# A change to a kernel

A Trainium2 kernel in raw Bass. Each change is traced through the code before it is run; then its result is given, and at the end why.

## The inputs

From the reference program:

~~~python
kernel_name = 'mk_prb_d2_jaxref_r8_2f1d19'
~~~

The reference program's inputs, by name, type and shape:

~~~text
L0_attn_x: float32 [8, 512, 128]
L0_attn_Wq: float32 [128, 128]
L0_attn_bq: float32 [128]
L0_attn_Wk: float32 [2, 128, 128]
L0_attn_bk: float32 [2, 128]
L0_attn_Wv: float32 [2, 128, 128]
L0_attn_bv: float32 [2, 128]
L0_attn_Wo: float32 [128, 128]
L0_attn_bo: float32 [128]
L0_attn_ln_g: float32 [128]
L0_attn_ln_b: float32 [128]
L0_ffn_router_w: float32 [8, 128]
L0_ffn_router_b: float32 [8]
L0_ffn_expert_w: float32 [8, 128, 128]
L0_ffn_expert_b: float32 [8, 128]
L1_attn_wq: float32 [128, 128]
L1_attn_wk: float32 [128, 128]
L1_attn_wv: float32 [128, 128]
L1_attn_wgq: float32 [128, 64]
L1_attn_wgk: float32 [128, 64]
L1_attn_wgv: float32 [128, 64]
L1_attn_r_out_w: float32 [64, 128]
L1_attn_gate_local_w: float32 [16, 8]
L1_attn_gate_remote_w: float32 [16, 8]
L1_attn_w_out: float32 [128, 128]
L1_ffn_gate_w: float32 [8, 128]
L1_ffn_w1: float32 [8, 128, 512]
L1_ffn_b1: float32 [8, 512]
L1_ffn_w2: float32 [8, 512, 128]
L1_ffn_b2: float32 [8, 128]
~~~

## The kernel

This version passes the check below. Parts that the changes do not touch are left out, as marked.

~~~python
from contextlib import ExitStack
import concourse.bass as bass
from concourse import mybir
F32 = mybir.dt.float32
BF16 = mybir.dt.bfloat16
I32 = mybir.dt.int32
ALU = mybir.AluOpType
ACT = mybir.ActivationFunctionType
AX = mybir.AxisListType.X
P = 128
EPS = 1e-5
NEG = -1e30
BAD_ROW = 1 << 20
class Chain:
    def __init__(self, eng, sem):
        self.eng, self.sem, self.n = eng, sem, 0
    def after(self, ins):
        ins.then_inc(self.sem, 1)
        self.n += 1
    def sync(self):
        self.eng.wait_ge(self.sem, self.n)
    def link(self, ins):
        self.after(ins)
        self.sync()
    def restart(self):
        self.sync()
        self.eng.sem_clear(self.sem)
        self.n = 0
def build(nc, d, out, sorted0, sorted1, ydram):
    B, S, C = d["L0_attn_x"].shape
    E = d["L0_ffn_router_w"].shape[0]
    F = d["L1_ffn_w1"].shape[2]
    NK = d["L0_attn_Wk"].shape[0]
    LAT = d["L1_attn_wgq"].shape[1]
    H, LH, HD, W, NL = 16, 8, 8, 32, 64
    T = S // P
    NT = B * T
    FC = F // P
    ROW = C + 2
# ... lines 40 to 42 left out
    NB = S // W
# ... lines 44 to 47 left out
    x_v = d["L0_attn_x"].rearrange("b (t p) c -> p (b t) c", p=P)
# ... lines 49 to 51 left out
    with ctx:
        def sb(name, shape, dt=F32):
            return ctx.enter_context(nc.sbuf_tensor(name, shape, dt))
        def sem(name):
# ... lines 56 to 62 stand in the diff
        mix0 = sb("mix0", [P, 2 * E * C])
        mix0_e = mix0[:, :].rearrange("p (e a c) -> p e a c", e=E, a=2)
        weT, eb_bc = mix0_e[:, :, 0, :], mix0_e[:, :, 1, :]
        pre_row = sb("pre_row", [P, ROW])[:, :]
        ident = sb("ident", [P, P])
        onesb = sb("onesb", [P, 512], BF16)
        lower = sb("lower", [P, P], BF16)
# ... lines 70 to 77 left out
        wqT = sb("wqT", [C, C])
        wkT = sb("wkT", [C, NK * C])
        wvT = sb("wvT", [C, NK, C])
        wog = sb("wog", [C, C])
# ... lines 82 to 95 stand in the diff
        wgq = sb("wgq", [C, LAT])
# ... lines 97 to 114 left out
        gate = sb("gate", [P, 2, NT])
# ... lines 116 to 126 left out
        st_all = sb("st_all", [P, NT, 6])
        mean = sb("mean", [P, NT])
        nq = sb("nq", [P, NT])
        st4 = sb("st4", [P, T, 6])
        mv4 = sb("mv4", [P, T, 2])
        rstd = sb("rstd", [P, NT])
        SPACE = 20620
        arena = sb("arena", [P, SPACE + E * F])
        w1 = arena[:, SPACE:SPACE + E * F].rearrange("p (e f) -> p e f", e=E)
        at, limit = [0], [SPACE]
        def start_views(n=0):
            at[0] = n
        def view(n, parts=P, dt=F32):
            a = arena[0:parts, at[0]:at[0] + n]
            at[0] += n
            assert at[0] <= limit[0], at[0]
            return a if dt == F32 else a.bitcast(dt)
        psum = ctx.enter_context(nc.psum_tensor("psum", [P, 8, 512], F32))
        s_x = sem("s_x")
# ... lines 146 to 152 stand in the diff
        s_chain = sem("s_chain")
# ... lines 154 to 167 stand in the diff
        s_rex = sem("s_rex")
# ... lines 169 to 175 stand in the diff
            eng.sem_inc(s_alone, 1)
# ... lines 177 to 195 stand in the diff
                (raw[:, 5, :], d["L0_attn_Wo"]),
                (raw_r[:, 0, :], d["L0_ffn_router_w"]),
                (raw_r[:, 1, :], d["L1_ffn_gate_w"]),
                (raw_e, d["L0_ffn_expert_w"].rearrange("e o c -> o e c")),
                (raw_b, d["L1_ffn_b1"].rearrange("e (j f) -> (e j) f", f=P)),
# ... lines 201 to 217 stand in the diff
                (wq1[:, :], d["L1_attn_wq"]),
# ... lines 219 to 222 left out
                (wgv[:, :], d["L1_attn_wgv"]),
# ... lines 224 to 231 stand in the diff
            prefill(sorted1, s_pre[1])
        def setup_pool(g):
            ch = Chain(g, s_pool)
# ... lines 235 to 240 stand in the diff
            ch.after(g.memset(row_m[:, :], 1.0))
# ... lines 242 to 278 left out
            g.engine_nop().then_inc(s_const, 1)
        def setup_pe(pe):
# ... lines 281 to 321 stand in the diff
            v.wait_ge(s_const, 3)
            ch.link(v.tensor_reduce(head_m[:, :], block1[:, :].rearrange("p (g h) -> p h g", g=G), AX, ALU.add))
# ... lines 324 to 333 left out
            ch.restart()
        def batch(bt):
# ... lines 336 to 364 stand in the diff
                tiles = [i * 2 * T + t for t in range(2 * T)]
                if layer:
# ... lines 367 to 384 stand in the diff
                ch.link(v.tensor_tensor(rs, rs, rs, ALU.mult))
# ... lines 386 to 413 stand in the diff
            else:
                v.tensor_tensor(lg[:, :, :], src, rb_bc[:, :].unsqueeze(1).to_broadcast([P, NT, E]),
                                ALU.add).then_inc(s_lgu, 1)
# ... lines 417 to 470 stand in the diff
            ch = Chain(v, s_chain)
            nt = NT1 if layer else NT0
            v.wait_ge(s_lgu, layer + 1)
# ... lines 474 to 476 left out
            v.engine_nop().then_inc(s_rt, 1)
# ... lines 478 to 493 left out
            v.engine_nop().then_inc(s_rt, 1)
            v.wait_ge(s_rex, layer + 1)
            ch.link(v.tensor_reduce(den[:, :], ex[:, :, :], AX, ALU.add))
            ch.link(v.reciprocal(gate[:, 0, :], den[:, :]))
            if layer:
                ch.link(v.tensor_tensor(rc[:, :, :], ex[:, :, :], m2[:, :, :], ALU.mult))
# ... lines 500 to 507 stand in the diff
            while step < NT:
# ... lines 509 to 515 left out
            v.engine_nop().then_inc(s_rt, 1)
# ... lines 517 to 543 left out
        def routing_act(act, layer):
            act.wait_ge(s_rt, 3 * layer + 1)
            act.activation(ex[:, :, :], ra[:, :, :], ACT.Exp).then_inc(s_rex, 1)
# ... lines 547 to 557 stand in the diff
                                     in_=xr_all[:, t, :], in_offset=None, bounds_check=dst.shape[0] - 1,
                                     oob_is_err=False).then_inc(s_sc, 16)
# ... lines 560 to 565 left out
        a_uk = view(B * 2 * S)
# ... lines 567 to 580 stand in the diff
        a_bd = view(C)
# ... lines 582 to 598 stand in the diff
        (b_kh, b_g, b_gs, b_gt, b_gts, b_st, b_bd, b_out, b_ve, b_sq, b_rl, b_on, b_oTp, b_oTs, b_wo, b_w, b_xu) = (
            sem(n) for n in ("b_kh b_g b_gs b_gt b_gts b_st b_bd b_out b_ve b_sq b_rl b_on b_oTp b_oTs b_wo "
# ... lines 601 to 605 left out
        g_wl = [sem(f"g_wl{r}") for r in range(2)]
# ... lines 607 to 630 stand in the diff
                sp.wait_ge(g_idr, g - 1)
            sp.dma_start(g_x[g % 2], sorted0.rearrange("(n p) c -> p n c", p=P)[:, 4 * g:4 * g + 4, :]).then_inc(
                g_ld[g % 2], 16)
            if g >= 2:
                sp.wait_ge(g_yr, g)
            for j in range(4):
                e = sp.value_load(expert[0:1, 0, 4 * g + j:4 * g + j + 1], min_val=0, max_val=E - 1)
                sp.dma_start(g_w[g % 2][:, j, :, :].rearrange("p a c -> p (a c)"),
                             mix0_e[:, bass.ds(e, 1), :, :].rearrange("p o a c -> p (o a c)")).then_inc(
                    g_wl[g % 2], 16)
        def before(grp):
# ... lines 642 to 693 left out
                    bounds_check=ydram.shape[0] - 1, oob_is_err=False).then_inc(g_sc[r], 16)
# ... lines 695 to 709 stand in the diff
                pe.wait_ge(a_sqr, b + 1)
# ... lines 711 to 765 left out
        def state_pe(pe, three, two, one, grp):
# ... lines 767 to 785 left out
            if two:
# ... lines 787 to 795 stand in the diff
                group_pe_transposes(pe, grp)
# ... lines 797 to 805 stand in the diff
                pe.wait_ge(b_kh, b + 1)
                for k in range(NK):
# ... lines 808 to 898 left out
        def state_pool(g, three, two, one, grp):
            if three:
# ... lines 901 to 903 left out
                xb = x_all[:, bass.ds(b * T, T), :]
                g.tensor_tensor(xb, xb, a_w.rearrange("p (t c) -> p t c", t=T), ALU.add).then_inc(b_xu, 1)
            if before(grp):
                group_pool(g, before(grp))
# ... lines 908 to 924 stand in the diff
        f_y = [view(C) for _ in range(RING)]
# ... lines 926 to 1052 left out
        def y0_loads(sp):
            for r in range(2):
                sp.wait_ge(g_sc[r], 64 * (NGR // 2))
# ... lines 1056 to 1059 left out
        start_views()
# ... lines 1061 to 1067 stand in the diff
        c_gk = view(LH * NL).rearrange("p (h n) -> p h n", h=LH)
# ... lines 1069 to 1080 left out
        c_xp = view(2 * NL).rearrange("p (b n) -> p b n", b=2)
# ... lines 1082 to 1111 left out
        c_prdy = [sem(f"c_prdy{n}") for n in range(2)]
# ... lines 1113 to 1119 stand in the diff
        def acc(name, bt):
            k = ACC.index(name) % 4
            return psum[:, k, :], c_rdy[k], c_free[k], acc_uses[name, bt[0]] + bt[1] * (2 * len(ACC) // 4)
# ... lines 1123 to 1127 left out
# ... lines 1128 to 1135 stand in the diff
# ... lines 1136 to 1146 left out
# ... lines 1147 to 1160 stand in the diff
            def begin(bank):
                o, rdy, free, n = bank
                pe.wait_ge(free, n)
                return o, rdy
# ... lines 1165 to 1181 stand in the diff
# ... lines 1182 to 1186 left out
                else:
                    w = dict(Q=wq1[:, :], K=wk1[:, :], gl=wgate[:, 0, :, :].rearrange("p h e -> p (h e)"),
                             gr=wgate[:, 1, :, :].rearrange("p h e -> p (h e)"))[name]
                    mm = pe.matmul(o, w, xT, start=True, stop=True)
                mm.then_inc(rdy, 1)
            def scores(u):
                o, rdy = begin(acc(f"S{u}", cur))
# ... lines 1194 to 1378 left out
        def attn1_dve(v, prev, cur, nxt):
            ch = Chain(v, s_chain)
            def bank(x):
                o, rdy, free, n = x
# ... lines 1383 to 1391 stand in the diff
                o, free = bank(pt_bank("GK", cur))
                v.tensor_tensor(c_gk[0:LAT, :, :], o[0:LAT, 0:NL].unsqueeze(1).to_broadcast([LAT, LH, NL]),
                                gk_m[:, 0:LH].unsqueeze(2).to_broadcast([LAT, LH, NL]), ALU.mult).then_inc(free, 1)
                v.wait_ge(free, pt_bank("GK", cur)[3] + 1)
                v.sem_inc(c_gkr, 1)
            def joined():
                o, free = bank(acc("remo", prev))
                v.scalar_tensor_tensor(out=c_cb, in0=c_tr, scalar=1.0, in1=o, op0=ALU.add,
                                       op1=ALU.mult).then_inc(free, 1)
                v.wait_ge(free, acc("remo", prev)[3] + 1)
                v.tensor_tensor(c_cb, c_cb, c_lg, ALU.add).then_inc(c_cbr, 1)
            def onto_stream():
                o, free = bank(acc("out", prev))
                xb = x_all[:, bass.ds(batch(prev) * T, T), :]
# ... lines 1406 to 1465 left out
            ch.restart()
# ... lines 1467 to 1473 stand in the diff
            stage(eng, (B - 1, 0), None, None)
        s_ids = sem("s_ids")
        def ids1(g):
            g.wait_ge(s_sc, 16 * NT * 2)
# ... lines 1478 to 1484 left out
# ... lines 1485 to 1491 stand in the diff
# ... lines 1492 to 1495 left out
            for b in range(B):
# ... lines 1497 to 1499 left out
                sp.dma_start(out_v[:, b * T:(b + 1) * T, :], x_all[:, b * T:(b + 1) * T, :]).then_inc(s_out, 16)
            sp.wait_ge(s_out, 16 * B)
        def last_act(act):
            with act.Fori(0, B // Z) as i:
                for r in range(Z):
                    b = i * Z + r
                    act.wait_ge(z_ld[r], (i + 1) * 32)
                    for t in range(T):
                        ins = act.activation(z_y[r][:, 0, t, :], z_y[r][:, 0, t, :], ACT.Copy,
                                             scale=gate[:, 0, bass.ds(b * T + t, 1)])
                    ins.then_inc(z_s, 1)
        def last_dve(v):
            ch = Chain(v, s_chain)
            with v.Fori(0, B // Z) as i:
                for r in range(Z):
                    b = i * Z + r
                    v.wait_ge(z_ld[r], (i + 1) * 32)
                    for t in range(T):
                        n = b * T + t
                        xt = x_all[:, bass.ds(n, 1), :].rearrange("p a c -> p (a c)")
# ... lines 1520 to 1525 left out
                    xb = x_all[:, bass.ds(b * T, T), :]
                    v.tensor_tensor(xb, xb, z_y[r][:, 0, :, :], ALU.add).then_inc(z_x, 1)
                    ch.restart()
# ... lines 1529 to 1546 stand in the diff
            last_sp(sp)
# ... lines 1548 to 1554 stand in the diff
# ... lines 1555 to 1558 left out
# ... lines 1559 to 1632 stand in the diff
# ... lines 1633 to 1636 left out
def kernel(**inputs):
# ... lines 1638 to 1647 left out
    rows = shape[0] * shape[1]
    experts = inputs["L0_ffn_router_w"].shape[0]
    out = nc.dram_tensor("out_0_dram", shape, F32, kind="ExternalOutput").ap()
    sorted0 = nc.dram_tensor("sorted0", (rows + experts * P, shape[2] + 2), F32, kind="Internal").ap()
# ... lines 1652 to 1656 left out
~~~

## The check

Each version is built for the chip and then run in the instruction-level simulator with its race detector on. The run must end, and the outputs must be finite and agree with the reference within bounds. A version can fail by a data race, a semaphore race, a deadlock, NaN or inf, wrong values, a read of memory that it has not written, or a refusal by the build. The simulator fills memory that was never written with NaN and refuses most reads of bytes that still belong to an earlier tile.

## Change 1, to the kernel above

~~~diff
--- before.py
+++ after.py
@@ -56,7 +56,7 @@
             return ctx.enter_context(nc.semaphore(name))
         x_all = sb("x_all", [P, NT, C])
         xr_all = sb("xr_all", [P, NT, ROW])
-        xnT_all = sb("xnT_all", [C, NT * P])
+        xnT_all = sb("xnT_all", [C, B * (W + S)])
         w2 = sb("w2", [P, E * FC, C])
         b1T = sb("b1T", [P, E * FC])
         b2_bc = sb("b2_bc", [P, E, C])
@@ -82,14 +82,13 @@
         woT = sb("woT", [C, C])
         rwT = sb("rwT", [C, 2, E])
         ones_row = sb("ones_row", [1, P])[:, :]
-        bo_bc = sb("bo_bc", [P, C])
         bv_bc = sb("bv_bc", [P, NK, C])
         rb_bc = sb("rb_bc", [P, E])
         lng = sb("lng", [C, 1])
         lnb = sb("lnb", [C, 1])
         bo_row = sb("bo_row", [1, C])
-        bparts = sb("bparts", [1, 3, 3 * C], BF16)
-        b3 = sb("b3", [P, 3 * C], BF16)
+        bparts = sb("bparts", [3, 3, 4 * C], BF16)
+        b3 = sb("b3", [P, 4 * C], BF16)
         wq1 = sb("wq1", [C, C])
         wk1 = sb("wk1", [C, C])
         wv1 = sb("wv1", [C, C])
@@ -146,7 +145,6 @@
         s_w = sem("s_w")
         s_w2 = sem("s_w2")
         s_w3 = sem("s_w3")
-        s_b3 = sem("s_b3")
         s_const = sem("s_const")
         s_pool = sem("s_pool")
         s_pre = [sem(f"s_pre{n}") for n in range(2)]
@@ -154,14 +152,15 @@
         s_achain = sem("s_achain")
         s_tr = sem("s_tr")
         s_trc = sem("s_trc")
-        s_split = sem("s_split")
+        s_bp = sem("s_bp")
+        s_setv = sem("s_setv")
+        s_seta = sem("s_seta")
         s_phase = sem("s_phase")
         s_xn = sem("s_xn")
         s_tp = sem("s_tp")
         s_xT = sem("s_xT")
         s_lgu = sem("s_lgu")
         s_lg = sem("s_lg")
-        s_cp = sem("s_cp")
         s_stat = sem("s_stat")
         s_root = sem("s_root")
         s_rt = sem("s_rt")
@@ -169,7 +168,6 @@
         s_rps = sem("s_rps")
         s_slot = sem("s_slot")
         s_sc = sem("s_sc")
-        s_bo = sem("s_bo")
         s_out = sem("s_out")
         s_alone = sem("s_alone")
         def alone(eng):
@@ -177,19 +175,24 @@
         def phase_end(eng, n):
             eng.drain().then_inc(s_phase, 1)
             eng.wait_ge(s_phase, 3 * n)
+        def xnT(b, lo=0, hi=S):
+            return xnT_all[:, b * (W + S) + W + lo:b * (W + S) + W + hi]
         start_views()
         raw = view(6 * C).rearrange("p (n c) -> p n c", n=6)
         raw_e = view(E * C).rearrange("p (n c) -> p n c", n=E)
         raw_r = view(2 * C, parts=E).rearrange("p (n c) -> p n c", n=2)
         raw_b = view(P, parts=E * FC)
-        brow = view(3 * C, parts=1)
-        bres = view(3 * C, parts=1)
+        brow = view(4 * C, parts=3)
+        bres = view(4 * C, parts=3)
         N_W = 15
         def load_list(eng, sem_, pairs):
             for dst, src in pairs:
                 eng.dma_start(dst, src).then_inc(sem_, 16)
-        def setup_loads(sp):
-            load_list(sp, s_w, [
+        def x_loads(sp):
+            for b in range(B):
+                sp.dma_start(x_all[:, b * T:(b + 1) * T, :], x_v[:, b * T:(b + 1) * T, :]).then_inc(s_x, 16)
+        def setup_loads(act):
+            load_list(act, s_w, [
                 (raw[:, 0, :], d["L0_attn_Wq"]),
                 (raw[:, 1:3, :], d["L0_attn_Wk"].rearrange("k o c -> o k c")),
                 (raw[:, 3:5, :], d["L0_attn_Wv"].rearrange("k o c -> o k c")),
@@ -201,17 +204,17 @@
                 (lng[:, :], d["L0_attn_ln_g"].rearrange("(c o) -> c o", o=1)),
                 (lnb[:, :], d["L0_attn_ln_b"].rearrange("(c o) -> c o", o=1)),
                 (bo_row[:, :], d["L0_attn_bo"].rearrange("(o c) -> o c", o=1)),
-                (brow[:, 0:C], d["L0_attn_bq"].rearrange("(o c) -> o c", o=1)),
-                (brow[:, C:3 * C], d["L0_attn_bk"].rearrange("(o k) c -> o (k c)", o=1)),
+                (brow[:, 0:C], d["L0_attn_bq"].partition_broadcast(3)),
+                (brow[:, C:3 * C], d["L0_attn_bk"].rearrange("k c -> (k c)").partition_broadcast(3)),
                 (bv_bc[:, :, :], d["L0_attn_bv"].partition_broadcast(P)),
                 (rb_bc[:, :], d["L0_ffn_router_b"].partition_broadcast(P))])
-            for b in range(B):
-                sp.dma_start(x_all[:, b * T:(b + 1) * T, :], x_v[:, b * T:(b + 1) * T, :]).then_inc(s_x, 16)
         N_W2 = 11
         def late_loads(sp):
             def prefill(dst, sem_):
                 v = dst.rearrange("(n p) c -> p n c", p=P)
                 sp.dma_start(v, pre_row.unsqueeze(1).to_broadcast([P, dst.shape[0] // P, ROW])).then_inc(sem_, 16)
+            sp.wait_ge(s_const, 2)
+            prefill(sorted0, s_pre[0])
             load_list(sp, s_w2, [
                 (glr[:, 0, :], d["L1_attn_gate_local_w"].rearrange("h e -> (h e)").partition_broadcast(P)),
                 (glr[:, 1, :], d["L1_attn_gate_remote_w"].rearrange("h e -> (h e)").partition_broadcast(P)),
@@ -224,8 +227,6 @@
                 (rout[:, :], d["L1_attn_r_out_w"]),
                 (wout[:, :], d["L1_attn_w_out"]),
                 (eb_bc, d["L0_ffn_expert_b"].partition_broadcast(P))])
-            sp.wait_ge(s_const, 2)
-            prefill(sorted0, s_pre[0])
             load_list(sp, s_w3, [
                 (w2[:, :, :], d["L1_ffn_w2"].rearrange("e (j f) h -> f (e j) h", f=P)),
                 (b2_bc[:, :, :], d["L1_ffn_b2"].partition_broadcast(P))])
@@ -235,6 +236,8 @@
             ch.after(g.memset(ident[:, :], 0.0))
             ch.after(g.memset(onesb[:, :], 1.0))
             ch.after(g.memset(b3[:, :], 0.0))
+            ch.after(g.memset(ones_row, 1.0))
+            ch.after(g.memset(xnT_all[:, :].rearrange("p (b n) -> p b n", b=B)[:, :, 0:W], 0.0))
             ch.after(g.memset(pre_row, 0.0))
             ch.after(g.memset(block1[:, :], 1.0))
             ch.after(g.memset(bmask[:, :, :], float(S) ** -2))
@@ -281,41 +284,62 @@
             pe.wait_ge(s_const, 2)
             pe.wait_ge(s_w, 16 * N_W)
             for i in range(4):
-                pe.transpose(psum[:, 0, i * C:(i + 1) * C], raw[:, i, :], ident[:, :])
+                pe.transpose(psum[:, 3, i * C:(i + 1) * C], raw[:, i, :], ident[:, :])
             for i in range(2):
-                mm = pe.transpose(psum[:, 1, i * C:(i + 1) * C], raw[:, 4 + i, :], ident[:, :])
+                mm = pe.transpose(psum[:, 4, i * C:(i + 1) * C], raw[:, 4 + i, :], ident[:, :])
             for i in range(2):
-                pe.transpose(psum[:, 1, 2 * C + i * E:2 * C + (i + 1) * E], raw_r[:, i, :], ident[0:E, 0:E])
-            mm = pe.transpose(psum[:, 1, 3 * C:3 * C + E * FC], raw_b, ident[0:E * FC, 0:E * FC])
+                pe.transpose(psum[:, 4, 2 * C + i * E:2 * C + (i + 1) * E], raw_r[:, i, :], ident[0:E, 0:E])
+            mm = pe.transpose(psum[:, 4, 3 * C:3 * C + E * FC], raw_b, ident[0:E * FC, 0:E * FC])
             mm.then_inc(s_tr, 1)
             for e in range(E):
-                mm = pe.transpose(psum[:, 2 + e // 4, (e % 4) * C:(e % 4 + 1) * C], raw_e[:, e, :], ident[:, :])
+                mm = pe.transpose(psum[:, 5 + e // 4, (e % 4) * C:(e % 4 + 1) * C], raw_e[:, e, :], ident[:, :])
             mm.then_inc(s_tr, 1)
-            pe.wait_ge(s_trc, 1)
-            pe.matmul(psum[:, 4, 0:C], lnb[:, 0:1].to_broadcast([C, P]), woT[:, :], start=True, stop=False)
-            pe.wait_ge(s_split, 1)
-            pe.matmul(psum[:, 4, 0:C], ones_row, bo_row[:, :], start=False, stop=True).then_inc(s_tr, 1)
+        def setup_pe_bias(pe):
+            pe.wait_ge(s_seta, 2)
+            pe.matmul(psum[:, 7, 0:C], lnb[:, 0:1].to_broadcast([C, P]), woT[:, :], start=True, stop=False)
+            pe.matmul(psum[:, 7, 0:C], ones_row, bo_row[:, :], start=False, stop=True).then_inc(s_tr, 1)
+        def setup_act(act):
+            act.wait_ge(s_w, 16 * N_W)
+            act.wait_ge(s_tr, 1)
+            act.activation(rwT[:, :, :].rearrange("p a e -> p (a e)"), psum[:, 4, 2 * C:2 * C + 2 * E],
+                           ACT.Copy).then_inc(s_seta, 1)
+            act.activation(woT[:, :], psum[:, 4, C:2 * C], ACT.Copy).then_inc(s_seta, 1)
+            act.activation(wog[:, :], psum[:, 4, C:2 * C], ACT.Copy, scale=lng[:, 0:1]).then_inc(s_seta, 1)
+            act.activation(b1T[:, :], psum[:, 4, 3 * C:3 * C + E * FC], ACT.Copy).then_inc(s_seta, 1)
+            act.wait_ge(s_tr, 2)
+            act.activation(weT, psum[:, 5:7, :].rearrange("p a (b c) -> p (a b) c", c=C), ACT.Copy).then_inc(s_seta, 1)
+        N_SETA = 5
         def setup_dve(v):
-            ch = Chain(v, s_chain)
-            v.memset(ones_row, 1.0).then_inc(s_split, 1)
-            v.wait_ge(s_w, 16 * N_W)
             v.wait_ge(s_tr, 1)
-            ch.after(v.tensor_tensor(wqT[:, :], psum[:, 0, 0:C], ident[:, :], ALU.add))
-            ch.after(v.tensor_tensor(wkT[:, :].rearrange("p (k c) -> p k c", k=NK),
-                                     psum[:, 0, C:3 * C].rearrange("p (k c) -> p k c", k=NK),
-                                     ident[:, :].unsqueeze(1).to_broadcast([P, NK, C]), ALU.add))
-            ch.after(v.tensor_tensor(wvT[:, 0, :], psum[:, 0, 3 * C:4 * C], ident[:, :], ALU.add))
-            ch.after(v.tensor_tensor(wvT[:, 1, :], psum[:, 1, 0:C], ident[:, :], ALU.add))
-            ch.after(v.tensor_copy(rwT[:, :, :].rearrange("p a e -> p (a e)"), psum[:, 1, 2 * C:2 * C + 2 * E]))
-            ch.after(v.tensor_scalar(wog[:, :], psum[:, 1, C:2 * C], lng[:, 0:1], None, ALU.mult))
-            ch.after(v.tensor_copy(b1T[:, :], psum[:, 1, 3 * C:3 * C + E * FC]))
-            v.tensor_copy(woT[:, :], psum[:, 1, C:2 * C]).then_inc(s_trc, 1)
-            ch.sync()
-            v.wait_ge(s_tr, 2)
-            ch.after(v.tensor_copy(weT, psum[:, 2:4, :].rearrange("p a (b c) -> p (a b) c", c=C)))
+            v.tensor_tensor(wqT[:, :], psum[:, 3, 0:C], ident[:, :], ALU.add).then_inc(s_setv, 1)
+            v.tensor_tensor(wkT[:, :].rearrange("p (k c) -> p k c", k=NK),
+                            psum[:, 3, C:3 * C].rearrange("p (k c) -> p k c", k=NK),
+                            ident[:, :].unsqueeze(1).to_broadcast([P, NK, C]), ALU.add).then_inc(s_setv, 1)
+            v.tensor_tensor(wvT[:, 0, :], psum[:, 3, 3 * C:4 * C], ident[:, :], ALU.add).then_inc(s_setv, 1)
+            v.tensor_tensor(wvT[:, 1, :], psum[:, 4, 0:C], ident[:, :], ALU.add).then_inc(s_setv, 1)
             v.wait_ge(s_tr, 3)
-            v.tensor_copy(bo_bc[:, :], psum[:, 4, 0:C]).then_inc(s_bo, 1)
-            ch.restart()
+            v.tensor_copy(brow[:, 3 * C:4 * C], psum[0:3, 7, 0:C]).then_inc(s_setv, 1)
+        N_SETV = 5
+        def biases_pool(g):
+            g.wait_ge(s_w, 16 * N_W)
+            g.wait_ge(s_setv, N_SETV)
+            g.tensor_copy(bparts[:, 0, :], brow).then_inc(s_bp, 1)
+            g.wait_ge(s_bp, 1)
+            g.tensor_tensor(bres, brow, bparts[:, 0, :], ALU.subtract).then_inc(s_bp, 1)
+            g.wait_ge(s_bp, 2)
+            g.tensor_copy(bparts[:, 1, :], bres).then_inc(s_bp, 1)
+            g.wait_ge(s_bp, 3)
+            g.tensor_tensor(bres, bres, bparts[:, 1, :], ALU.subtract).then_inc(s_bp, 1)
+            g.wait_ge(s_bp, 4)
+            g.tensor_copy(bparts[:, 2, :], bres).then_inc(s_bp, 1)
+            g.wait_ge(s_bp, 5)
+            for k in range(3):
+                g.tensor_scalar(bparts[:, k, :], bparts[:, k, :], ident[0:3, k:k + 1], None, ALU.mult).then_inc(s_bp, 1)
+            g.wait_ge(s_bp, 8)
+            g.tensor_tensor(bparts[:, 0, :], bparts[:, 0, :], bparts[:, 1, :], ALU.add).then_inc(s_bp, 1)
+            g.wait_ge(s_bp, 9)
+            g.tensor_tensor(b3[0:3, :], bparts[:, 0, :], bparts[:, 2, :], ALU.add).then_inc(s_bp, 1)
+        N_BP = 10
         def layer1_dve(v):
             ch = Chain(v, s_chain)
             v.wait_ge(s_w2, 16 * N_W2)
@@ -336,29 +360,19 @@
             return bt[0] + bt[1] * 2
         def two_deep(eng, stage):
             stage(eng, None, (0, 0))
-            with eng.Fori(0, B // 2 - 1) as i:
+            for i in range(B // 2 - 1):
                 stage(eng, (0, i), (1, i))
                 stage(eng, (1, i), (2, i))
             stage(eng, (B - 2, 0), (B - 1, 0))
             stage(eng, (B - 1, 0), None)
-        def biases_dve(v):
-            ch = Chain(v, s_chain)
-            ch.link(v.tensor_copy(bparts[:, 0, :], brow[:, :]))
-            ch.link(v.tensor_tensor(bres[:, :], brow[:, :], bparts[:, 0, :], ALU.subtract))
-            ch.link(v.tensor_copy(bparts[:, 1, :], bres[:, :]))
-            ch.link(v.tensor_tensor(bres[:, :], bres[:, :], bparts[:, 1, :], ALU.subtract))
-            v.tensor_copy(bparts[:, 2, :], bres[:, :]).then_inc(s_split, 1)
-            v.wait_ge(s_split, 2)
-            ch.restart()
         start_views(8200)
-        xns = [view(T * C).rearrange("p (t c) -> p t c", t=T) for _ in range(2)]
-        xns_T = [view(T * P) for _ in range(2)]
         yl = [view(T * C).rearrange("p (t c) -> p t c", t=T) for _ in range(2)]
         s_yl = [sem(f"s_yl{r}") for r in range(2)]
         s_yu = sem("s_yu")
-        s_xT2 = sem("s_xT2")
         s_rn = sem("s_rn")
         NP2 = B // 2
+        def flat(a, n):
+            return a[:, n:n + 1, :].rearrange("p a c -> p (a c)")
         def norm_dve(v, layer):
             def statistics(i):
                 ch = Chain(v, s_chain)
@@ -367,18 +381,19 @@
                     for t, n in enumerate(tiles):
                         if t % T == 0:
                             v.wait_ge(s_yl[t // T], 16 * (i + 1))
-                        xt = x_all[:, bass.ds(n, 1), :].rearrange("p a c -> p (a c)")
+                        xt = flat(x_all, n)
                         ch.after(v.scalar_tensor_tensor(out=xt, in0=yl[t // T][:, t % T, :],
-                                                        scalar=gate[:, 0, bass.ds(n, 1)], in1=xt,
+                                                        scalar=gate[:, 0, n:n + 1], in1=xt,
                                                         op0=ALU.mult, op1=ALU.add))
                     ch.sync()
                     v.sem_inc(s_yu, 2)
-                for n in tiles:
-                    xt = x_all[:, bass.ds(n, 1), :].rearrange("p a c -> p (a c)")
-                    ch.after(v.bn_stats(st_all[:, bass.ds(n, 1), :].rearrange("p a c -> p (a c)"), xt))
+                for t, n in enumerate(tiles):
+                    if not layer and t % T == 0:
+                        v.wait_ge(s_x, 16 * (n // T + 1))
+                    ch.after(v.bn_stats(flat(st_all, n), flat(x_all, n)))
                 ch.sync()
-                me, qe, mo, qo = (st_all[:, bass.ds(i * 2 * T, 2 * T), k] for k in (1, 2, 4, 5))
-                m, rs, q = (a[:, bass.ds(i * 2 * T, 2 * T)] for a in (mean, rstd, nq))
+                me, qe, mo, qo = (st_all[:, i * 2 * T:(i + 1) * 2 * T, k] for k in (1, 2, 4, 5))
+                m, rs, q = (a[:, i * 2 * T:(i + 1) * 2 * T] for a in (mean, rstd, nq))
                 ch.after(v.tensor_tensor(m, me, mo, ALU.add))
                 ch.after(v.tensor_tensor(rs, me, mo, ALU.subtract))
                 ch.link(v.tensor_tensor(q, qe, qo, ALU.add))
@@ -386,28 +401,28 @@
                 ch.link(v.scalar_tensor_tensor(out=rs, in0=rs, scalar=C / 4.0, in1=q, op0=ALU.mult, op1=ALU.add))
                 v.tensor_scalar(rs, rs, 1.0 / C, EPS, ALU.mult, ALU.add).then_inc(s_stat, 1)
                 ch.restart()
-            def copies(i):
-                for r in range(2):
-                    b = i * 2 + r
-                    v.wait_ge(s_xn, B * layer + b + 1)
-                    v.tensor_copy(xr_all[:, bass.ds(b * T, T), 0:C], xns[r]).then_inc(s_cp, 1)
-            def scales(i):
+            def rows(i):
                 ch = Chain(v, s_chain)
-                m, rs = (a[:, bass.ds(i * 2 * T, 2 * T)] for a in (mean, rstd))
+                m, rs = (a[:, i * 2 * T:(i + 1) * 2 * T] for a in (mean, rstd))
                 v.wait_ge(s_root, NP2 * layer + i + 1)
                 alone(v)
                 ch.link(v.reciprocal(rs, rs))
-                v.scalar_tensor_tensor(out=m, in0=m, scalar=-0.5, in1=rs, op0=ALU.mult,
-                                       op1=ALU.mult).then_inc(s_rn, 1)
+                ch.link(v.scalar_tensor_tensor(out=m, in0=m, scalar=-0.5, in1=rs, op0=ALU.mult, op1=ALU.mult))
+                for b in (2 * i, 2 * i + 1):
+                    for t in range(T):
+                        n = b * T + t
+                        ins = v.tensor_scalar(xr_all[:, n, 0:C], flat(x_all, n), rstd[:, n:n + 1], mean[:, n:n + 1],
+                                              ALU.mult, ALU.add)
+                    ins.then_inc(s_xn, 1)
                 ch.restart()
             statistics(0)
-            scales(0)
-            with v.Fori(1, NP2) as i:
+            for i in range(1, NP2):
                 statistics(i)
-                copies(i - 1)
-                scales(i)
-            copies(NP2 - 1)
-            v.wait_ge(s_lg, B * (layer + 1) + 2)
+                rows(i - 1)
+                if i == 2 and not layer:
+                    setup_dve(v)
+            rows(NP2 - 1)
+            v.wait_ge(s_lg, B * (layer + 1))
             src = psum[:, 2, 0:NT * E].rearrange("p (t e) -> p t e", t=NT)
             if layer:
                 v.tensor_copy(lg[:, :, :], src).then_inc(s_lgu, 1)
@@ -417,54 +432,39 @@
         def norm_pe(pe, layer):
             def stage(pe, prev, cur):
                 if cur:
-                    r = cur[0] % 2
-                    k = batch(cur) + B * layer
+                    b = batch(cur)
+                    k = b + B * layer
                     pe.wait_ge(s_xn, k + 1)
-                    pe.wait_ge(s_xT2, k + 1)
+                    if k >= 2:
+                        pe.wait_ge(s_xT, k - 1)
                     for t in range(T):
-                        mm = pe.transpose(psum[:, r, t * P:(t + 1) * P], xns[r][:, t, :], ident[:, :])
+                        mm = pe.transpose(psum[:, b % 2, t * P:(t + 1) * P], xr_all[:, b * T + t, 0:C], ident[:, :])
                     mm.then_inc(s_tp, 1)
                 if prev:
-                    r = prev[0] % 2
                     b = batch(prev)
                     pe.wait_ge(s_xT, b + (B * layer + 1))
                     for t in range(T):
-                        mm = pe.matmul(psum[:, 2, bass.ds(b * (T * E) + t * E, E)],
-                                       xns_T[r][:, t * P:(t + 1) * P], rwT[:, layer, :], start=True, stop=True)
+                        mm = pe.matmul(psum[:, 2, b * (T * E) + t * E:b * (T * E) + (t + 1) * E],
+                                       xnT(b, t * P, (t + 1) * P), rwT[:, layer, :], start=True, stop=True)
                     mm.then_inc(s_lg, 1)
             two_deep(pe, stage)
         def norm_act(act, layer):
-            def roots(i):
-                rs = rstd[:, bass.ds(i * 2 * T, 2 * T)]
+            def root(i):
+                rs = rstd[:, i * 2 * T:(i + 1) * 2 * T]
                 act.wait_ge(s_stat, i + (NP2 * layer + 1))
                 act.activation(rs, rs, ACT.Sqrt).then_inc(s_root, 1)
-            def rows(i):
-                act.wait_ge(s_rn, i + (NP2 * layer + 1))
-                for r in range(2):
-                    b = i * 2 + r
-                    k = b + B * layer
-                    act.wait_ge(s_tp, k + 1)
-                    act.wait_ge(s_cp, k + 1)
-                    for t in range(T):
-                        n = bass.ds(b * T + t, 1)
-                        ins = act.activation(xns[r][:, t, :], x_all[:, n, :].rearrange("p a c -> p (a c)"),
-                                             ACT.Identity, bias=mean[:, n], scale=rstd[:, n])
-                    ins.then_inc(s_xn, 1)
             def channels(i):
-                for r in range(2):
-                    b = i * 2 + r
-                    k = b + B * layer
-                    act.wait_ge(s_tp, k + 3)
-                    act.wait_ge(s_lg, k + 1)
-                    act.activation(xns_T[r], psum[:, r, :], ACT.Copy).then_inc(s_xT, 1)
-                    act.activation(xnT_all[:, bass.ds(b * S, S)], psum[:, r, :], ACT.Copy).then_inc(s_xT2, 1)
-            roots(0)
-            with act.Fori(0, NP2 - 1) as i:
-                rows(i)
-                roots(i + 1)
+                for b in (2 * i, 2 * i + 1):
+                    act.wait_ge(s_tp, B * layer + b + 1)
+                    act.activation(xnT(b), psum[:, b % 2, :], ACT.Copy).then_inc(s_xT, 1)
+            root(0)
+            root(1)
+            if not layer:
+                setup_act(act)
+            for i in range(NP2):
+                if i + 2 < NP2:
+                    root(i + 2)
                 channels(i)
-            rows(NP2 - 1)
-            channels(NP2 - 1)
         def bc_e(a):
             return a.unsqueeze(2).to_broadcast([P, NT, E])
         def routing_dve(v, layer):
@@ -500,8 +500,8 @@
                 ch.link(v.tensor_reduce(tie[:, :], rc[:, :, :], AX, ALU.add))
                 ch.link(v.tensor_tensor(gate[:, 1, :], tie[:, :], gate[:, 0, :], ALU.mult))
             v.wait_ge(s_rps, layer + 1)
-            tot = psum[:, 5, 0:NT * E].rearrange("p (t e) -> p t e", t=NT)
-            before = psum[:, 4, 0:NT * E].rearrange("p (t e) -> p t e", t=NT)
+            tot = psum[:, 7, 0:NT * E].rearrange("p (t e) -> p t e", t=NT)
+            before = psum[:, 6, 0:NT * E].rearrange("p (t e) -> p t e", t=NT)
             ch.link(v.tensor_copy(ra[:, :, :], tot))
             src, dst = ra, rc
             step = 1
@@ -547,11 +547,11 @@
         def routing_pe(pe, layer):
             pe.wait_ge(s_rt, 3 * layer + 2)
             m = mb[:, :, :].rearrange("p t e -> p (t e)")
-            pe.matmul(psum[:, 4, 0:NT * E], lower[:, :], m, start=True, stop=True)
-            pe.matmul(psum[:, 5, 0:NT * E], onesb[:, 0:P], m, start=True, stop=True).then_inc(s_rps, 1)
+            pe.matmul(psum[:, 6, 0:NT * E], lower[:, :], m, start=True, stop=True)
+            pe.matmul(psum[:, 7, 0:NT * E], onesb[:, 0:P], m, start=True, stop=True).then_inc(s_rps, 1)
         def scatter_pool(g, layer, choice, dst):
             g.wait_ge(s_slot, layer + 1)
-            g.wait_ge(s_cp, B * (layer + 1) + 2)
+            g.wait_ge(s_xn, B * (layer + 1))
             g.wait_ge(s_pre[layer], 16)
             for t in range(NT):
                 g.indirect_dma_start(out=dst, out_offset=bass.IndirectOffsetOnAxis(ap=slot[:, choice, t:t + 1], axis=0),
@@ -567,14 +567,13 @@
         a_zqs = view(B * S)
         a_nn = view(B * NN)
         both = at[0]
-        a_xT = [view(S) for _ in range(2)]
         a_uq = [view(S) for _ in range(2)]
         a_tk = [view(2 * S) for _ in range(2)]
         a_sq = [view(S) for _ in range(2)]
         a_k2 = view(2 * S)
+        assert at[0] - both <= 6600
         start_views(both)
         a_kh = [view(2 * S).rearrange("p (t k c) -> p t k c", t=T, k=NK) for _ in range(2)]
-        a_zq = [view(S) for _ in range(2)]
         a_G = view(2 * NG).rearrange("p (k c) -> p k c", k=NK)
         a_GT = view(2 * C).rearrange("p (k c) -> p k c", k=NK)
         a_s = view(2 * C).rearrange("p (k c) -> p k c", k=NK)
@@ -582,17 +581,17 @@
         a_on = view(S).rearrange("p (t c) -> p t c", t=T)
         a_oT = view(S)
         a_w = view(S)
-        g_x = [view(4 * ROW).rearrange("p (j c) -> p j c", j=4) for _ in range(2)]
         g_y = view(4 * C).rearrange("p (j c) -> p j c", j=4)
         g_xT = view(4 * P)
+        a_o = [view(S).rearrange("p (t c) -> p t c", t=T) for _ in range(2)]
+        assert at[0] - both <= 6600
+        start_views(both + 6600)
+        g_x = [view(4 * ROW).rearrange("p (j c) -> p j c", j=4) for _ in range(2)]
         g_w = [view(8 * C).rearrange("p (j a c) -> p j a c", j=4, a=2) for _ in range(2)]
-        a_o = [view(S).rearrange("p (t c) -> p t c", t=T) for _ in range(2)]
         limit[0] = SPACE
         small = [cmp_[:, k:k + n] for k, n in ((0, NKN), (NKN, NQN), (NKN + NQN, NQN), (NKN + 2 * NQN, T),
                                                (NKN + 2 * NQN + T, T), (NKN + 2 * NQN + 2 * T, T))]
         a_kn, a_rq, a_ve, a_rl, a_nb = small[0], small[1:3], small[3], small[4], small[5]
-        a_ld = [sem(f"a_ld{r}") for r in range(2)]
-        b_ld = [sem(f"b_ld{r}") for r in range(2)]
         (a_q, a_tqr, a_uqr, a_zqr, a_sqr, a_nsq, a_nsu, a_k, a_tkr, a_ukr, a_k2r, a_red, a_root, b_all) = (
             sem(n) for n in ("a_q a_tqr a_uqr a_zqr a_sqr a_nsq a_nsu a_k a_tkr a_ukr a_k2r a_red a_root "
                              "b_all").split())
@@ -607,24 +606,10 @@
         g_sc = [sem(f"g_sc{r}") for r in range(2)]
         NGR = NT0 // 4
         assert NGR == B + 2
-        def attn0_loads(sp):
-            sp.wait_ge(s_phase, 6)
-            for b in range(B):
-                if b >= 2:
-                    sp.wait_ge(a_k, b - 1)
-                sp.dma_start(a_xT[b % 2], xnT_all[:, b * S:(b + 1) * S]).then_inc(a_ld[b % 2], 16)
-            sp.wait_ge(b_all, 1)
-            for b in range(B):
-                if b >= 2:
-                    sp.wait_ge(b_out, b - 1)
-                sp.dma_start(a_zq[b % 2], a_zqs[:, b * S:(b + 1) * S]).then_inc(b_ld[b % 2], 16)
-                if b == 0:
-                    sp.wait_ge(s_sc, 16 * NT)
-                    group_load(sp, 0)
-                    group_load(sp, 1)
-                else:
-                    group_load(sp, b + 1)
-            group_load(sp, B + 1)
+        def group_loads(sp):
+            sp.wait_ge(s_sc, 16 * NT)
+            for grp in range(NGR):
+                group_load(sp, grp)
         def group_load(sp, g):
             if g >= 2:
                 sp.wait_ge(g_xTp, g - 1)
@@ -695,15 +680,14 @@
         def feat_pe(pe, prev, cur):
             if cur:
                 b, r = batch(cur), cur[0] % 2
-                pe.wait_ge(a_ld[r], (cur[1] + (cur[0] // 2 + 1)) * 16)
                 pe.wait_ge(a_uqr, b + 1)
                 pe.matmul(psum[:, r, :], b3[:, 0:C], onesb[:, :], start=True, stop=False)
-                pe.matmul(psum[:, r, :], wqT[:, :], a_xT[r], start=False, stop=True).then_inc(a_q, 1)
+                pe.matmul(psum[:, r, :], wqT[:, :], xnT(b), start=False, stop=True).then_inc(a_q, 1)
                 pe.wait_ge(a_ukr, b + 1)
                 for t in range(T):
                     o = psum[:, 2 + 2 * r + t // 2, (t % 2) * 2 * C:(t % 2 + 1) * 2 * C]
                     pe.matmul(o, onesb[:, 0:P], b3[:, C:3 * C], start=True, stop=False)
-                    mm = pe.matmul(o, a_xT[r][:, t * P:(t + 1) * P], wkT[:, :], start=False, stop=True)
+                    mm = pe.matmul(o, xnT(b, t * P, (t + 1) * P), wkT[:, :], start=False, stop=True)
                 mm.then_inc(a_k, 1)
             if prev:
                 b, r = batch(prev), prev[0] % 2
@@ -787,9 +771,8 @@
                 b, r = batch(two), two[0] % 2
                 pe.wait_ge(b_bd, b + 1)
                 alone(pe)
-                pe.wait_ge(b_ld[r], (two[1] + (two[0] // 2 + 1)) * 16)
                 for t in range(T):
-                    mm = pe.matmul(psum[:, 4, t * C:(t + 1) * C], a_zq[r][:, t * P:(t + 1) * P],
+                    mm = pe.matmul(psum[:, 4, t * C:(t + 1) * C], a_zqs[:, b * S + t * P:b * S + (t + 1) * P],
                                    a_bd, start=True, stop=True)
                 mm.then_inc(b_out, 1)
             if three:
@@ -797,9 +780,11 @@
                 b = batch(three)
                 pe.wait_ge(b_oTs, b + 1)
                 pe.wait_ge(b_w, b + 1)
+                pe.matmul(psum[:, 7, :], onesb[:, 0:P], b3[:, 3 * C:4 * C].unsqueeze(1).to_broadcast([P, T, C]),
+                          start=True, stop=False, skip_group_check=True)
                 for t in range(T):
                     mm = pe.matmul(psum[:, 7, t * C:(t + 1) * C], a_oT[:, t * P:(t + 1) * P], wog[:, :],
-                                   start=True, stop=True)
+                                   start=False, stop=(t == T - 1), skip_group_check=True)
                 mm.then_inc(b_wo, 1)
             if one:
                 b, r = batch(one), one[0] % 2
@@ -908,17 +893,11 @@
         def states(eng, stage):
             stage(eng, None, None, (0, 0), (0, 0))
             stage(eng, None, (0, 0), (1, 0), (1, 0))
-            with eng.Fori(0, B // 2 - 1) as i:
+            for i in range(B // 2 - 1):
                 stage(eng, (0, i), (1, i), (2, i), (2, i))
                 stage(eng, (1, i), (2, i), (3, i), (3, i))
             stage(eng, (B - 2, 0), (B - 1, 0), None, (B, 0))
             stage(eng, (B - 1, 0), None, None, (B + 1, 0))
-        def bias_pool(g):
-            g.wait_ge(s_bo, 1)
-            g.wait_ge(s_phase, 6)
-            with g.Fori(0, B) as b:
-                xb = x_all[:, bass.ds(b * T, T), :]
-                g.tensor_tensor(xb, xb, bo_bc[:, :].unsqueeze(1).to_broadcast([P, T, C]), ALU.add).then_inc(s_bo, 1)
         start_views()
         RING = 8
         f_x = [view(ROW) for _ in range(RING)]
@@ -1061,7 +1040,6 @@
         W2 = 2 * W
         XP = W + S
         NP_ = NB // 2
-        c_xT = [view(XP) for _ in range(2)]
         c_kz = view(G * XP).rearrange("p (g n) -> p g n", g=G)
         c_q = mix0[:, 0:NB * P].rearrange("p (n h q) -> p n h q", n=NB, h=G)
         c_gq = view(S)
@@ -1113,7 +1091,6 @@
         c_pfree = [sem(f"c_pfree{n}") for n in range(2)]
         c_ordy = [sem(f"c_ordy{n}") for n in range(2)]
         c_ofree = [sem(f"c_ofree{n}") for n in range(2)]
-        c_ld = [sem(f"c_ld{n}") for n in range(2)]
         (c_init, c_xpr, c_qr, c_gqr, c_gkr, c_tr_, c_sxr, c_pr, c_pTr, c_zr, c_remr, c_rTr, c_cbr) = (
             sem(n) for n in ("c_init c_xpr c_qr c_gqr c_gkr c_tanh c_sxr c_pr c_pTr c_zr c_remr c_rTr "
                              "c_cbr").split())
@@ -1128,8 +1105,8 @@
         def attn1_init(g):
             ch = Chain(g, s_pool)
             g.sem_clear(s_pool)
-            g.wait_ge(s_phase, 12)
-            for a in (c_xT[0], c_xT[1], c_kz[:, 0, :], c_kz[:, 1, :], c_kz[:, 2, :], c_kz[:, 3, :]):
+            g.wait_ge(s_phase, 6)
+            for a in (c_kz[:, 0, :], c_kz[:, 1, :], c_kz[:, 2, :], c_kz[:, 3, :]):
                 ch.link(g.memset(a[:, 0:W], 0.0))
             step = S // NL
             ch.link(g.memset(c_gq[LAT:P, :], 1.0))
@@ -1147,14 +1124,6 @@
             ch.link(g.memset(c_gv[0:64, :, 0, HD:HD + 1], 1.0))
             ch.link(g.memset(c_gv[64:P, :, 1, HD:HD + 1], 1.0))
             g.engine_nop().then_inc(c_init, 1)
-        def attn1_loads(sp):
-            sp.wait_ge(c_init, 1)
-            for b in range(B):
-                if b >= 2:
-                    _, rdy, _, n = acc("gr", (b - 2, 0))
-                    sp.wait_ge(rdy, n)
-                    sp.wait_ge(c_xpr, b - 1)
-                sp.dma_start(c_xT[b % 2][:, W:XP], xnT_all[:, b * S:(b + 1) * S]).then_inc(c_ld[b % 2], 16)
         def unit_at(s, lag, prev, cur):
             return (s - lag, cur) if s >= lag else (U + s - lag, prev)
         def attn1_pe(pe, prev, cur, nxt):
@@ -1165,17 +1134,15 @@
             def project(name, bt):
                 if not bt:
                     return
-                r = bt[0] % 2
-                xT = c_xT[r][:, W:XP]
-                if name == "Q":
-                    pe.wait_ge(c_ld[r], (bt[1] + (bt[0] // 2 + 1)) * 16)
+                b = batch(bt)
+                xT = xnT(b)
                 if name in ("GV", "GK"):
                     pe.wait_ge(c_xpr, batch(bt) + 1)
                 o, rdy = begin(pt_bank(name, bt) if name == "GK" else acc(name, bt))
                 if name[0] == "V":
                     for j in range(NP_ // 2):
                         first = W * (int(name[1]) * HB + order[2 * j])
-                        mm = pe.matmul(o[:, j * C:(j + 1) * C], c_xT[r][:, first:first + 2 * W2], wv1[:, :],
+                        mm = pe.matmul(o[:, j * C:(j + 1) * C], xnT(b, first - W, first - W + 2 * W2), wv1[:, :],
                                        start=True, stop=True)
                 elif name == "GV":
                     mm = pe.matmul(o[:, 0:LAT], c_xp.rearrange("p b n -> p (b n)"), wgv[:, :], start=True,
@@ -1383,9 +1350,7 @@
                 v.wait_ge(rdy, n)
                 return o, free
             def pooled():
-                r = cur[0] % 2
-                v.wait_ge(c_ld[r], (cur[1] + (cur[0] // 2 + 1)) * 16)
-                ch.link(v.tensor_reduce(c_xp[:, 0, :], c_xT[r][:, W:XP].rearrange("p (n e) -> p n e", n=NL), AX,
+                ch.link(v.tensor_reduce(c_xp[:, 0, :], xnT(batch(cur)).rearrange("p (n e) -> p n e", n=NL), AX,
                                         ALU.add))
                 v.tensor_copy(c_xp[:, 1, :], c_xp[:, 0, :]).then_inc(c_xpr, 1)
             def latent_keys():
@@ -1467,7 +1432,7 @@
         def attn1(eng, stage):
             stage(eng, None, None, (0, 0))
             stage(eng, None, (0, 0), (1, 0))
-            with eng.Fori(0, B // 2 - 1) as i:
+            for i in range(B // 2 - 1):
                 stage(eng, (0, i), (1, i), (2, i))
                 stage(eng, (1, i), (2, i), (3, i))
             stage(eng, (B - 2, 0), (B - 1, 0), None)
@@ -1485,7 +1450,7 @@
         z_s = sem("z_s")
         z_x = sem("z_x")
         def last_sp(sp):
-            sp.wait_ge(s_phase, 15)
+            sp.wait_ge(s_phase, 9)
             for r in range(RING):
                 sp.wait_ge(f_sc[r], 16 * ((NT1U - r - 1) // RING + 1))
             def load(b):
@@ -1529,18 +1494,14 @@
         block = ctx.enter_context(nc.Block())
         @block.sync
         def _(sp):
-            setup_loads(sp)
+            x_loads(sp)
             late_loads(sp)
-            sp.wait_ge(s_split, 2)
-            for k in range(3):
-                sp.dma_start(b3[k:k + 1, :], bparts[:, k, :]).then_inc(s_b3, 16)
-            attn0_loads(sp)
-            sp.wait_ge(s_phase, 9)
+            group_loads(sp)
+            sp.wait_ge(s_phase, 3)
             sp.wait_ge(b_xu, 1 + B)
             y0_loads(sp)
             sp.dma_start(w1, d["L1_ffn_w1"].rearrange("e h f -> h e f")).then_inc(s_w3, 16)
-            attn1_loads(sp)
-            sp.wait_ge(s_phase, 15)
+            sp.wait_ge(s_phase, 9)
             sp.wait_ge(s_sc, 16 * NT * 3)
             sp.wait_ge(s_w3, 48)
             ffn_sp(sp)
@@ -1548,7 +1509,7 @@
         @block.gpsimd
         def _(g):
             setup_pool(g)
-            bias_pool(g)
+            biases_pool(g)
             scatter_pool(g, 0, 0, sorted0)
             states(g, state_pool)
             group_pool(g, (B + 1, 0))
@@ -1559,74 +1520,69 @@
             ffn_pool(g)
         @block.scalar
         def _(act):
-            phase_end(act, 1)
+            setup_loads(act)
             norm_act(act, 0)
-            phase_end(act, 2)
             routing_act(act, 0)
             two_deep(act, feat_act)
             roots_act(act)
             states(act, state_act)
-            phase_end(act, 3)
+            phase_end(act, 1)
             norm_act(act, 1)
-            phase_end(act, 4)
+            phase_end(act, 2)
             routing_act(act, 1)
             act.wait_ge(c_init, 1)
             attn1(act, attn1_act)
-            phase_end(act, 5)
+            phase_end(act, 3)
             ffn_act(act)
             last_act(act)
         @block.vector
         def _(v):
-            for s, n in [(s_tp, 2), (s_lg, 2), (s_xT2, 2), (s_cp, 2), (a_uqr, 2), (a_zqr, 2), (a_ukr, 2),
+            for s, n in [(a_uqr, 2), (a_zqr, 2), (a_ukr, 2),
                          (a_nsu, 2), (a_nsq, 1), (a_red, 1), (b_w, 1), (b_xu, 1), (g_yr, 1)] + [
                     (q, 1) for q in c_free + c_pfree + c_ofree]:
                 v.sem_inc(s, n)
-            setup_dve(v)
-            phase_end(v, 1)
-            v.wait_ge(s_x, 16 * B)
             norm_dve(v, 0)
-            phase_end(v, 2)
-            biases_dve(v)
             routing_dve(v, 0)
+            two_deep(v, feat_dve)
             layer1_dve(v)
-            v.wait_ge(s_bo, 1 + B)
-            two_deep(v, feat_dve)
             roots_dve(v)
             states(v, state_dve)
             group_results(v, (B + 1, 0))
-            phase_end(v, 3)
+            phase_end(v, 1)
             v.wait_ge(s_sc, 16 * NT)
             v.wait_ge(b_xu, 1 + B)
             norm_dve(v, 1)
-            phase_end(v, 4)
+            phase_end(v, 2)
             routing_dve(v, 1)
             v.wait_ge(c_init, 1)
             attn1(v, attn1_dve)
-            phase_end(v, 5)
+            phase_end(v, 3)
             v.wait_ge(s_w3, 48)
             ffn_dve(v)
             last_dve(v)
         @block.tensor
         def _(pe):
             setup_pe(pe)
-            phase_end(pe, 1)
+            setup_pe_bias(pe)
+            pe.wait_ge(s_seta, 1)
             norm_pe(pe, 0)
-            phase_end(pe, 2)
             pe.wait_ge(s_const, 3)
+            pe.wait_ge(s_seta, N_SETA)
+            pe.wait_ge(s_setv, N_SETV)
             routing_pe(pe, 0)
-            pe.wait_ge(s_b3, 48)
-            pe.wait_ge(s_rt, 3)
+            pe.wait_ge(s_bp, N_BP)
+            pe.wait_ge(s_lgu, 1)
             two_deep(pe, feat_pe)
             pe.wait_ge(s_w2, 16 * N_W2)
             states(pe, state_pe)
             group_pe_products(pe, (B + 1, 0))
-            phase_end(pe, 3)
+            phase_end(pe, 1)
             norm_pe(pe, 1)
-            phase_end(pe, 4)
+            phase_end(pe, 2)
             routing_pe(pe, 1)
             pe.wait_ge(c_init, 1)
             attn1(pe, attn1_pe)
-            phase_end(pe, 5)
+            phase_end(pe, 3)
             pe.wait_ge(s_w3, 48)
             ffn_pe(pe)
 _INS = ["L0_attn_x", "L0_attn_Wq", "L0_attn_bq", "L0_attn_Wk", "L0_attn_bk", "L0_attn_Wv", "L0_attn_bv",
~~~

### Trace

1. The diff, in its order.
 - Declarations: `xnT_all` becomes B blocks of W+S columns. `bo_bc` goes; `bparts` and `b3` widen to 4*C, with `bparts` on 3 partitions.
 - Semaphores: `s_b3`, `s_split`, `s_cp`, `s_bo` go; `s_bp`, `s_setv`, `s_seta` come.
 - Loads: `x_loads` is alone on sync, ahead of the rest; the weight loads move to scalar; the `sorted0` prefill moves ahead of the `s_w2` list.
 - Pool: memsets of `ones_row` and of the pad columns, plus `biases_pool`.
 - Setup: transposes go to PSUM banks 3 to 6, the bias product to bank 7, and copies are split between `setup_act` and `setup_dve`.
 - Norm: rows are written on vector straight into `xr_all`, loops are unrolled, and `s_x` is waited per batch.
 - Routing uses banks 6 and 7.
 - Attention 0: staging copies go, `group_loads` stands alone, `g_x`/`g_w` sit at `both + 6600`, and the output bias enters through a matmul in bank 7.
 - Attention 1: `c_xT`, `c_ld` and its loads go.
 - Blocks: phases are renumbered from 5 to 3.

2. Sizes. `psum[:, r, :]` holds S = 512 columns, so T = 4. `NGR == B + 2` with NT0 = NT + E agrees with B = 8, E = 8, NT = 32. Thus NP2 = 4 and `for i in range(1, NP2)` runs 1, 2, 3; `setup_dve` runs once, at i = 2.

3. Can the setup order deadlock? Vector runs statistics(0), (1), rows(0), statistics(2), rows(1), then `setup_dve`. rows(1) needs `s_root` 2, which `root(0)` and `root(1)` give before `setup_act`. `setup_act` needs `s_tr` 1 from tensor, which needs only `s_const` and `s_w`. `s_tr` 3 needs `s_seta` 2, given after the `woT` copy. Tensor then needs `s_seta` 1 for `rwT`. No cycle appears.

4. Are norm's counts right with the seeds removed? For k = 0 and 1, tensor waits only for `s_xn` 1 and 2. At k = 2 it waits for `s_xT` 1, so bank 0 has been copied; at k = 7 it waits for 6. Scalar's `channels` waits for `s_tp` b+1. The last `s_lg` is 8, as vector waits. Layer 1 adds 8 on each. These close.

5. Phases. Three engines each add 1 at each end: 3, 6, 9. `attn1_init` waits 6, and sync waits 3 and 9. These agree.

6. Padding and bias. Block b has W pad columns, then S; V at first = 0 reads from -W, the pad zeroed on Pool. Later firsts end within the block if the earlier W+S buffer did. `b3` rows 0 to 2 receive the three bf16 parts, since each part is masked by column k of `ident` and then added. Rows above 2 stay zero. The bank 7 bias matmul has start=True over 512 columns, and the four products have start=False, so they accumulate.

7. Space. The first attention overlay takes 1024+2048+1024+1024 = 5120 of 6600. The second takes 6272 + 2*NG; NG is left out, so that assertion rests on an unprinted line. The top is both + 6600 + 1040 + 2048 = both + 9688, below the earlier both + 10384 + 2*NG.

8. Do the x loads order the statistics? `x_loads` issues `sp.dma_start(x_all[:, b * T:(b + 1) * T, :], ...).then_inc(s_x, 16)` for b = 0..7, with no wait between them. The earlier code waited `v.wait_ge(s_x, 16 * B)`, the full 128, where every increment must have arrived. The new code is `v.wait_ge(s_x, 16 * (n // T + 1))`. First trip: statistics(0), n = 0 waits 16 and n = 4 waits 32. Middle: n = 16 waits 80. Last: n = 28 waits 128. All eight transfers may be in flight at the first wait, each giving sixteen separate increments of 1. The Trainium skill (DMA, "Why a DMA increments its semaphore by 16") says two DMAs in flight on one semaphore can pass a 16*(k+1) wait before DMA k has landed, because engines of the later one fill the count. So 16 can be met by 15 increments of batch 0 and one of batch 1.

9. Does anything else close it? Before `bn_stats` vector only runs `sem_inc` seeds. The same queue does not help: the skill (DMA, "Two DMAs through the same engine are not ordered") leaves the completion semaphore as the only order. The older code keeps unthrottled transfers on one semaphore to a full-total wait (`s_w`, `s_w2`) and gives ping-pong loads one each (`g_ld[r]`, `s_yl[r]`). The partial waits at 16 to 112 stay open: increments of different transfers can meet them. The bytes of `x_all` behind them are unordered too.

10. Is `eb_bc` landed before `group_load` reads `mix0_e`? Its DMA signals `s_w2`. The earlier sync program came through `b_all`, behind `layer1_dve` and its `v.wait_ge(s_w2, 16 * N_W2)`. Now sync waits only `s_sc` 512, and the vector routing that leads there comes before `layer1_dve`. Printed lines show no `s_w2` wait on that path. This is a possible data race, later in the run; unprinted Pool setup lines could bear on it.

11. Bank 4: scalar reads it for `rwT`, `woT`, `wog`, `b1T`, and vector reads `psum[:, 4, 0:C]` for `wvT`, both after `s_tr` 1 and with no order between them. The Trainium skill (PSUM) counts two engines reading one bank × quadrant at once as a collision. Possible, and later than the first x waits.

12. Ranking. The ambiguous waits on `s_x` stand on every schedule and are at the very start of vector's work. The `eb_bc` read and bank 4 overlap come afterwards. The expected first failure is a semaphore race on `s_x`, with a data race as the nearest alternative.

Verdict before the run: it fails with a semaphore race (chance of passing: 12 in 100).

### Result

The version failed with a semaphore race.

~~~text
SemaphoreRace: DVE (I-4713) waits for semaphore $100 s_x >= 16, which can be met by SP (I-52) (incremented it to 16) and also by SP (I-56) (incremented it to 80): on hardware the wait may pass after either.
~~~

## Why change 1 failed

Another version passed the same check. Against the failing version (the hunks that bear on the fault; 3 others are left out):

~~~diff
--- before.py
+++ after.py
@@ -141,7 +141,7 @@
             assert at[0] <= limit[0], at[0]
             return a if dt == F32 else a.bitcast(dt)
         psum = ctx.enter_context(nc.psum_tensor("psum", [P, 8, 512], F32))
-        s_x = sem("s_x")
+        s_x = [sem(f"s_x{b}") for b in range(B)]
         s_w = sem("s_w")
         s_w2 = sem("s_w2")
         s_w3 = sem("s_w3")
@@ -190,7 +190,7 @@
                 eng.dma_start(dst, src).then_inc(sem_, 16)
         def x_loads(sp):
             for b in range(B):
-                sp.dma_start(x_all[:, b * T:(b + 1) * T, :], x_v[:, b * T:(b + 1) * T, :]).then_inc(s_x, 16)
+                sp.dma_start(x_all[:, b * T:(b + 1) * T, :], x_v[:, b * T:(b + 1) * T, :]).then_inc(s_x[b], 16)
         def setup_loads(act):
             load_list(act, s_w, [
                 (raw[:, 0, :], d["L0_attn_Wq"]),
@@ -285,8 +285,8 @@
             pe.wait_ge(s_w, 16 * N_W)
             for i in range(4):
                 pe.transpose(psum[:, 3, i * C:(i + 1) * C], raw[:, i, :], ident[:, :])
-            for i in range(2):
-                mm = pe.transpose(psum[:, 4, i * C:(i + 1) * C], raw[:, 4 + i, :], ident[:, :])
+            pe.transpose(psum[:, 7, 0:C], raw[:, 4, :], ident[:, :])
+            pe.transpose(psum[:, 4, C:2 * C], raw[:, 5, :], ident[:, :])
             for i in range(2):
                 pe.transpose(psum[:, 4, 2 * C + i * E:2 * C + (i + 1) * E], raw_r[:, i, :], ident[0:E, 0:E])
             mm = pe.transpose(psum[:, 4, 3 * C:3 * C + E * FC], raw_b, ident[0:E * FC, 0:E * FC])
@@ -316,7 +317,8 @@
                             psum[:, 3, C:3 * C].rearrange("p (k c) -> p k c", k=NK),
                             ident[:, :].unsqueeze(1).to_broadcast([P, NK, C]), ALU.add).then_inc(s_setv, 1)
             v.tensor_tensor(wvT[:, 0, :], psum[:, 3, 3 * C:4 * C], ident[:, :], ALU.add).then_inc(s_setv, 1)
-            v.tensor_tensor(wvT[:, 1, :], psum[:, 4, 0:C], ident[:, :], ALU.add).then_inc(s_setv, 1)
+            v.tensor_tensor(wvT[:, 1, :], psum[:, 7, 0:C], ident[:, :], ALU.add).then_inc(s_setv, 1)
+        def setup_dve_bias(v):
             v.wait_ge(s_tr, 3)
             v.tensor_copy(brow[:, 3 * C:4 * C], psum[0:3, 7, 0:C]).then_inc(s_setv, 1)
         N_SETV = 5
@@ -389,7 +391,7 @@
                     v.sem_inc(s_yu, 2)
                 for t, n in enumerate(tiles):
                     if not layer and t % T == 0:
-                        v.wait_ge(s_x, 16 * (n // T + 1))
+                        v.wait_ge(s_x[n // T], 16)
                     ch.after(v.bn_stats(flat(st_all, n), flat(x_all, n)))
                 ch.sync()
                 me, qe, mo, qo = (st_all[:, i * 2 * T:(i + 1) * 2 * T, k] for k in (1, 2, 4, 5))
@@ -607,6 +611,8 @@
         NGR = NT0 // 4
         assert NGR == B + 2
         def group_loads(sp):
+            sp.wait_ge(s_w2, 16 * N_W2)
+            sp.wait_ge(s_seta, N_SETA)
             sp.wait_ge(s_sc, 16 * NT)
             for grp in range(NGR):
                 group_load(sp, grp)
~~~

`x_loads` issues one transfer per batch with no wait between them, each ending `.then_inc(s_x, 16)`. `statistics(0)` starts at n = 0, where `v.wait_ge(s_x, 16 * (n // T + 1))` is a wait for 16. The message says I-52 raises `s_x` to 16 and I-56 raises it to 80. Since 80 = 5 × 16, these are likely the transfers of batches 0 and 4. Both can be in flight at that wait, so increments of a later batch can meet it.

The deciding rule is in the Trainium skill's DMA page. A transfer's sixteen increments arrive separately, so transfers that share a semaphore can fill a partial count before the first has landed. The message applies that rule. The kernel before the change was protected by `v.wait_ge(s_x, 16 * B)`, the full total, which needs every increment.

The repair is `s_x = [sem(f"s_x{b}") for b in range(B)]`, `.then_inc(s_x[b], 16)` and `v.wait_ge(s_x[n // T], 16)`. Each semaphore now has one transfer and a wait for its full 16. That is a cure: the count again implies landed data. A chip would be at risk too, since `bn_stats` could read `x_all` before the bytes arrive; the page records stale partitions from this pattern on trn2. For this kernel a chip run is not run.

The trace in hindsight. The forecast was right. Step 8 decided it: a wait for 16 beside unthrottled transfers on one semaphore. Step 9 closed the search for another ordering. The reported 80 is also the value step 8 gives for n = 16. With T = 4 and E = 8, `NGR == B + 2` holds for any B, so step 2's B = 8 rests on the printed shape of `L0_attn_x`, [8, 512, 128], and so do "eight transfers" and 128; the fault does not. Step 7 left NG open.

The result does not test steps 10 and 11. The passing version has neither fault: `group_loads` adds `sp.wait_ge(s_w2, 16 * N_W2)`, and the `wvT[:, 1, :]` source moves from bank 4 to bank 7. Both remain likely faults of the failing version, not run.

To carry over. When a full-total wait on a DMA semaphore is split into per-transfer waits, check whether several of those transfers can be in flight together; if so, a partial count on the shared semaphore does not show which transfer landed.
